# A change to a kernel

A Trainium2 kernel in raw Bass. Each change is traced through the code before it is run; then its result is given, and at the end why.

## The inputs

From the reference program:

~~~python
kernel_name = 'mk_prb_d1_jaxref_r8_d2275f'
_drawn_inputs = setup_inputs
def setup_inputs(seed: int=0):
    np.random.seed(seed)
    _w = jnp.asarray
    def _L0_attn_setup():
        import jax, jax.numpy as jnp
        import numpy as np
        B, S, E, H = (2, 256, 128, 8)
        DH = E // H
        F = DH // 2
        key = jax.random.key(seed)
        ks = jax.random.split(key, 7)
        sc = E ** (-0.5)
        return {'x': jax.random.normal(ks[0], (B, S, E), dtype=jnp.float32), 'Wq': jax.random.normal(ks[1], (E, E), dtype=jnp.float32) * sc, 'Wk': jax.random.normal(ks[2], (E, E), dtype=jnp.float32) * sc, 'Wv': jax.random.normal(ks[3], (E, E), dtype=jnp.float32) * sc, 'norm_w': jnp.ones((H, DH), dtype=jnp.float32), 'Wo': jax.random.normal(ks[4], (E, E), dtype=jnp.float32) * sc, 'bo': jnp.zeros((E,), dtype=jnp.float32), 'diff_weight': jnp.float32(0.2)}
    _L0_attn_in = _L0_attn_setup()
    def _L0_ffn_setup():
        import jax, jax.numpy as jnp
        import numpy as np
        D_MODEL, FF_DIM = (128, 256)
        N_SHARED, N_ROUTED, TOP_K = (1, 8, 2)
        BATCH, SEQ = (2, 256)
        key = jax.random.key(seed)
        ks = jax.random.split(key, 8)
        init = lambda k, shape: jax.random.normal(k, shape, jnp.float32) * 0.02
        x = jax.random.normal(ks[0], (BATCH, SEQ, D_MODEL), jnp.float32)
        Wg = init(ks[1], (D_MODEL, N_ROUTED))
        Ws1 = init(ks[2], (D_MODEL, FF_DIM))
        Ws3 = init(ks[3], (D_MODEL, FF_DIM))
        Ws2 = init(ks[4], (FF_DIM, D_MODEL))
        We1 = init(ks[5], (N_ROUTED, D_MODEL, FF_DIM))
        We3 = init(ks[6], (N_ROUTED, D_MODEL, FF_DIM))
        We2 = init(ks[7], (N_ROUTED, FF_DIM, D_MODEL))
        return {'x': x, 'Wg': Wg, 'Ws1': Ws1, 'Ws3': Ws3, 'Ws2': Ws2, 'We1': We1, 'We3': We3, 'We2': We2}
    _L0_ffn_in = _L0_ffn_setup()
    _d = {'L0_attn_x': _L0_attn_in['x'], 'L0_attn_Wq': _L0_attn_in['Wq'], 'L0_attn_Wk': _L0_attn_in['Wk'], 'L0_attn_Wv': _L0_attn_in['Wv'], 'L0_attn_norm_w': _L0_attn_in['norm_w'], 'L0_attn_Wo': _L0_attn_in['Wo'], 'L0_attn_bo': _L0_attn_in['bo'], 'L0_attn_diff_weight': _L0_attn_in['diff_weight'], 'L0_ffn_Wg': _L0_ffn_in['Wg'], 'L0_ffn_Ws1': _L0_ffn_in['Ws1'], 'L0_ffn_Ws3': _L0_ffn_in['Ws3'], 'L0_ffn_Ws2': _L0_ffn_in['Ws2'], 'L0_ffn_We1': _L0_ffn_in['We1'], 'L0_ffn_We3': _L0_ffn_in['We3'], 'L0_ffn_We2': _L0_ffn_in['We2']}
    _x0 = _d['L0_attn_x']
    _d['L0_attn_x'] = jax.random.normal(jax.random.fold_in(jax.random.key(seed), 1), (8, 512, 128), dtype=_x0.dtype)
    del _x0
    return _d
def setup_inputs(seed=0):
    import zlib
    import numpy as np
    out = dict(_drawn_inputs(seed))
    spreads = {'L0_attn_norm_w': (1.0, 0.2), 'L0_attn_bo': (0.0, 0.1)}
    factors = {'L0_ffn_Wg': 8.0,
     'L0_ffn_Ws1': 8.0,
     'L0_ffn_Ws3': 8.0,
     'L0_ffn_Ws2': 8.0,
     'L0_ffn_We1': 8.0,
     'L0_ffn_We3': 8.0,
     'L0_ffn_We2': 8.0}
    for name, (base, spread) in spreads.items():
        noise = np.random.default_rng([zlib.crc32(name.encode()), seed]).standard_normal(out[name].shape)
        drawn = base * np.exp(spread * noise) if base else spread * noise
        out[name] = jnp.asarray(drawn.astype(out[name].dtype))
    for name, factor in factors.items():
        out[name] = (out[name] * factor).astype(out[name].dtype)
    return out
~~~

## The kernel

This version passes the check below. Parts that the changes do not touch are left out, as marked.

~~~python
import concourse.bass as bass
from concourse import mybir
from contextlib import ExitStack
def differential_attention_moe_block(
    nc: bass.Bass,
    x_in: bass.AP,
    wqkv: bass.AP,
    wo: bass.AP,
    norm_w: bass.AP,
    bo: bass.AP,
    diff_weight: bass.AP,
    wgate: bass.AP,
    wexp: bass.AP,
    out: bass.AP,
):
    f32 = mybir.dt.float32
    f32r = mybir.dt.float32r
    bf16 = mybir.dt.bfloat16
    i32 = mybir.dt.int32
    ALU = mybir.AluOpType
    ACT = mybir.ActivationFunctionType
    AX = mybir.AxisListType.X
    BATCH, SEQ, D = x_in.shape
    P = 128
    H, DH, MAPS = 8, 16, 2
    FD = DH // MAPS
    HM = H * MAPS
    E = wgate.shape[1]
    FF = 256
    FC = FF // P
    TOPK, SHARED = 2, 1
    QT = SEQ // P
    NT = BATCH * QT
    PARTS, BAND, BANDS = 2, 32, 4
    STEP = PARTS * PARTS
    COLS = HM // BANDS
    HC = COLS // 2
    GROUPS = HM // 4
    QUADS = GROUPS * QT
    SLOTS = BATCH * QUADS
    SCALE = float(FD) ** -0.5
    LN_EPS, RMS_EPS = 1e-5, 2.0 ** -23
    VW, NP = 32, 12
    TOK = 256
    SH_TILES = BATCH * SEQ // TOK
    PIECES = BATCH * SEQ * TOPK // P + E
    RT_TILES = PIECES * P // TOK
    TILES = SH_TILES + RT_TILES
    ROWS = RT_TILES * TOK
    CMAX = BATCH * SEQ // P
    NW = 3
    POST = 7
    LEAD = 11
    RT_AT = [38 + 2 * r for r in range(RT_TILES)]
    SH_AT = [0, 2] + list(range(8, 36, 2))
    TILE_AT = sorted(SH_AT + RT_AT)
    LOAD_Y0 = RT_AT[-1] + 5
    COMBINE_AT = [SLOTS - LEAD + b for b in range(BATCH)]
    NORM_AT = [None, None] + [x - 13 for x in range(2, BATCH)]
    Z_AT = [-7, -3]
    PREFIX_AT = 4
    SCAT0 = 9
    FILLS, FILL_ROWS, FILL_EARLY = 12, 6, 6
    RING4 = 4 * (SLOTS - LEAD)
    W = D + 1
    NX = 4
    q_places, k_places = ((0, 1), (2, 3)), ((0, 2), (1, 3))
    TOKENS = BATCH * SEQ
    xs = nc.dram_tensor("xs", (ROWS, W), f32, kind="Internal").ap()
    yt = nc.dram_tensor("yt", (TOPK * TOKENS + P, D), f32, kind="Internal").ap()
    def tile_at(slot):
        return TILE_AT.index(slot) if slot in TILE_AT else None
    def routed(j):
        return RT_AT.index(TILE_AT[j]) if j is not None and TILE_AT[j] in RT_AT else None
    def shared(j):
        return SH_AT.index(TILE_AT[j]) if j is not None and TILE_AT[j] in SH_AT else None
    def tile_of(r):
        return TILE_AT.index(RT_AT[r])
    def weigh_at(slot):
        even = slot + 2 - slot % 2
        if slot % 2 == 0 or even >= SLOTS or tile_at(even) is not None:
            return even, 1
        return (even, 3) if even % 4 == 0 else (even + 1, 1)
    def rest(slot):
        return 3 if slot >= 0 and slot % 2 == 0 else 1
    def norm_at(slot):
        return NORM_AT.index(slot) if slot in NORM_AT else None
    ctx = ExitStack()
    with ctx:
        def sb(name, shape, dt=f32):
            return ctx.enter_context(nc.sbuf_tensor(name, shape, dt))
        def pb(name):
            return ctx.enter_context(nc.psum_tensor(name, [P, SEQ], f32))
        def sem(name):
            return ctx.enter_context(nc.semaphore(name))
        ident = sb("ident", [P, P])
        ident_b = sb("ident_b", [P, P], bf16)
# ... lines 98 to 113 left out
        xn = sb("xn", [P, NT, W])
# ... lines 115 to 144 left out
        def scratch(at, blocks):
            return wrt_all[:, at * NT * E:(at + blocks) * NT * E].rearrange("p (i e) -> p i e", e=E)
# ... lines 147 to 163 left out
        def y_rows(b):
            if b < BATCH // 2:
                at = TOPK * SEQ * b
                flat = xn[:, :, :].rearrange("p i d -> p (i d)")[:, at:at + TOPK * SEQ]
                return flat.rearrange("p (k t d) -> p k t d", k=TOPK, d=D)
            op = (qop[0] if b < BATCH - 2 else kop[0])[:, b % 2 * TOPK:b % 2 * TOPK + TOPK, :]
            return op.bitcast(f32).rearrange("p k (t d) -> p k t d", d=D)
        gbuf = [y_rows(b) for b in range(BATCH)]
        S = [pb(f"S{i}") for i in range(2)]
        ST = [pb(f"ST{i}") for i in range(2)]
        O = pb("O")
        F = [pb(f"F{i}") for i in range(3)]
        def st_bank(n):
            return ST[n % 2] if n < RING4 or n % 4 < 2 else S[n % 2]
        def s_bank(n):
            return S[n % 2] if n >= 4 * LEAD else (S[0], S[1], ST[0], ST[1], O)[n % 5]
        s_x = [sem(f"x_loaded{b}") for b in range(BATCH)]
        s_wqkv, s_small, s_wsh = sem("wqkv_loaded"), sem("small_loaded"), sem("wsh_loaded")
        s_id, s_idb, s_const, s_half, s_wo = sem("ident_set"), sem("ident_b_set"), sem("const_steps"), sem("half_set"), sem("wo_scaled")
        s_ones, s_v0, s_tri = sem("ones_set"), sem("v_set"), sem("tri_set")
        s_pz, s_fill, s_rset = sem("zero_rows_set"), sem("xs_filled"), sem("route_consts")
        s_ln, s_rstd, s_nb, s_xn, s_bias = sem("ln_steps"), sem("rstd_ready"), sem("nbias_ready"), sem("xn_ready"), sem("bias_added")
        s_xT, s_xTc, s_z, s_eg = sem("xT_ready"), sem("xT_copied"), sem("z_ready"), sem("gate_exp")
        s_wg0, s_zc, s_zt = sem("wg_zeroed"), sem("z_copied"), sem("z_turned")
        s_rt, s_pre, s_pc, s_sc = sem("route_steps"), sem("prefix_ready"), sem("prefix_copied"), sem("xs_scattered")
        s_q, s_k, s_v = sem("q_ready"), sem("k_ready"), sem("v_ready")
        s_q1, s_k1, s_qr, s_kr, s_vc = sem("q_hi"), sem("k_hi"), sem("q_lo"), sem("k_lo"), sem("v_copied")
        s_qf, s_kf = sem("q_full"), sem("k_full")
        s_lay = [sem("op_half0"), sem("op_half1")]
        s_s, s_mx, s_ms, s_mT, s_mc = sem("s_ready"), sem("max_done"), sem("max_parts"), sem("mT_ready"), sem("m_copied")
        s_ml = [sem("m_rows0"), sem("m_rows1")]
        s_st, s_p, s_av, s_oe = sem("st_ready"), sem("probs_ready"), sem("av_done"), sem("O_copied")
        s_ot, s_oc, s_inv, s_un = sem("oT_ready"), sem("o_all_ready"), sem("o_inv_ready"), sem("unpack_steps")
        s_ss, s_rms, s_nT, s_nc, s_pj, s_pd = sem("ss_steps"), sem("rms_ready"), sem("nT_ready"), sem("nT_copied"), sem("proj_ready"), sem("proj_added")
        s_wl = [sem(f"w_loaded{i}") for i in range(NW)]
        s_xl = [sem(f"xs_loaded{i}") for i in range(NX)]
        s_xt, s_xtc = sem("xsT_ready"), sem("xsT_copied")
        s_h1, s_h3, s_th, s_u, s_hid = sem("h1_ready"), sem("h3_ready"), sem("tanh_ready"), sem("u_ready"), sem("hid_ready")
        s_y, s_ysh, s_yc = sem("y_ready"), sem("shared_added"), sem("y_copied")
        s_ids = sem("row_ids_set")
        s_ys = [sem(f"y_scattered{i}") for i in range(2)]
        s_g = [sem(f"gathered{b}") for b in range(BATCH)]
        s_cmb, s_out = sem("combine_steps"), sem("out_stored")
        block = ctx.enter_context(nc.Block())
        LN_A = 9
        R_HOT, R_IDX, R_LOAD, R_STEPS = 14, 33, 36, 41
        R_DVE = {n: n for n in range(14)} | {19: 24, 20: 25} | {n: n + 3 for n in range(29, 41)}
        R_POOL = {n: 4 if n < 19 else 6 for n in (14, 15, 16, 17, 18, 21, 22, 23, 24, 25, 26, 27, 28)}
        def lay_part(engine, par, hf, src, parts, op, a, places):
            for r in places[a]:
                engine.dma_start(op[par][r::STEP, HC * hf:HC * hf + HC, :].bitcast(f32),
                                 parts[src, a, :].bitcast(f32)).then_inc(s_lay[hf], 16)
        @block.sync
        def _(sp):
            def load_x(b):
                sp.dma_start(base[:, QT * b:QT * b + QT, :], x_in[b].rearrange("(t p) d -> p t d", p=P)).then_inc(s_x[b], 16)
            def lay_q(b, hf):
                src = slice(64 * hf, 64 * hf + 64)
                sp.wait_ge(s_q1, b + 1)
                lay_part(sp, b % 2, hf, src, qparts, qop, 0, q_places)
                sp.wait_ge(s_qr, b + 1)
                lay_part(sp, b % 2, hf, src, qparts, qop, 1, q_places)
            def lay_k(b, hf):
                src = slice(64 * hf, 64 * hf + 64)
                sp.wait_ge(s_k1, b + 1)
                lay_part(sp, b % 2, hf, src, kparts, kop, 0, k_places)
                sp.wait_ge(s_kr, b + 1)
                lay_part(sp, b % 2, hf, src, kparts, kop, 1, k_places)
            def lay_half(b, hf):
                lay_q(b, hf)
                lay_k(b, hf)
            def lay_m(n):
                hf = n % 2
                sp.wait_ge(s_mc, n + 1)
                if n >= 2:
                    sp.wait_ge(s_st, 32 * (n - 1))
                for a in range(PARTS):
                    src = a * BANDS * HC
                    sp.dma_start(mop[a::BAND, HC * hf:HC * hf + HC, :].bitcast(f32),
                                 mrows[n % 2][src:src + BANDS * HC, :]).then_inc(s_ml[hf], 16)
            def load_tile(r):
                if r == 0:
                    sp.wait_ge(s_rt, R_LOAD)
                if r >= NW:
                    sp.wait_ge(s_y, tile_of(r - NW) + 1)
                for i in range(2):
                    e = sp.value_load(jidx[0:1, 2 * r + i:2 * r + i + 1], min_val=0, max_val=E - 1)
                    sp.dma_start(wrt[2 * (r % NW) + i][:, :], wexp[bass.ds(e, 1), :, :].rearrange("e p f -> (e p) f")).then_inc(s_wl[r % NW], 16)
                if r == 0:
                    sp.wait_ge(s_sc, 16 * TOPK * NT)
                if r >= NX:
                    sp.wait_ge(s_ys[1], 16 * (r - NX + 1))
                sp.dma_start(xst[r % NX][:, :, :], xs[TOK * r:TOK * r + TOK, :].rearrange("(s p) d -> p s d", p=P)).then_inc(s_xl[r % NX], 16)
            def load_y(b):
                if b == 0:
                    sp.wait_ge(s_ys[1], 16 * RT_TILES)
                if b == BATCH // 2:
                    sp.wait_ge(s_s, 4 * QUADS * (BATCH - 1))
                    sp.wait_ge(s_st, 4 * QUADS * (BATCH - 1))
                for k in range(TOPK):
                    at = TOKENS * k + SEQ * b
                    sp.dma_start(gbuf[b][:, k, :, :], yt[at:at + SEQ, :].rearrange("(t p) d -> p t d", p=P)).then_inc(s_g[b], 16)
            def store_out(n):
                sp.wait_ge(s_cmb, 8 * (n + 1))
                sp.dma_start(out[n].rearrange("(t p) d -> p t d", p=P), base[:, QT * n:QT * n + QT, :]).then_inc(s_out, 16)
            def store_last(h):
                n, t0 = BATCH - 1, 2 * h
                sp.wait_ge(s_pd, QT * n + t0 + 2)
                sp.dma_start(out[n, P * t0:P * t0 + 2 * P].rearrange("(t p) d -> p t d", p=P),
                             base[:, QT * n + t0:QT * n + t0 + 2, :]).then_inc(s_out, 16)
            def fill(n):
                sp.dma_start(xs.rearrange("(p n r) d -> n p r d", p=P, n=FILLS)[n],
                             xst[0][:, 0:1, :].to_broadcast([P, FILL_ROWS, W])).then_inc(s_fill, 16)
# ... lines 277 to 297 left out
            for slot in range(-LEAD, SLOTS + POST):
# ... lines 299 to 310 left out
                    lay_m(2 * b + 1)
                if s == 15 and 0 <= b + 1 < BATCH:
                    lay_m(2 * (b + 1))
                if 0 <= slot < FILLS - FILL_EARLY:
                    sp.wait_ge(s_st, 4 * slot + 1)
                    fill(FILL_EARLY + slot)
                r = routed(tile_at(slot + 3))
                if r is not None:
                    load_tile(r)
                if LOAD_Y0 <= slot < LOAD_Y0 + BATCH:
                    load_y(slot - LOAD_Y0)
                if slot - 1 in COMBINE_AT[:-1]:
                    store_out(COMBINE_AT.index(slot - 1))
            for h in range(2):
                store_last(h)
            sp.wait_ge(s_out, 16 * (BATCH + 1))
        def over(col, width):
            return col.unsqueeze(2).to_broadcast([col.shape[0], col.shape[1], width])
        @block.gpsimd
        def _(gp):
            G = nc.gpsimd
            G.memset(half[:, :], -0.5).then_inc(s_half, 1)
            G.memset(ident[:, :], 0.0).then_inc(s_id, 1)
            G.memset(ident_b[:, :], 0.0).then_inc(s_idb, 1)
            gp.wait_ge(s_id, 1)
            G.affine_select(out=ident[:, :], in_=ident[:, :], compare_op=ALU.not_equal, fill=1.0, base=0,
                            pattern=[[-1, P]], channel_multiplier=1).then_inc(s_id, 1)
            gp.wait_ge(s_idb, 1)
            G.affine_select(out=ident_b[:, :], in_=ident_b[:, :], compare_op=ALU.not_equal, fill=1.0, base=0,
                            pattern=[[-1, P]], channel_multiplier=1).then_inc(s_idb, 1)
            gp.wait_ge(s_half, 1)
            def ln_pow(b0, b1):
                gp.wait_ge(s_ln, LN_A * b1)
                at = slice(QT * b0, QT * b1)
                G.tensor_tensor(rstd[:, at], ve[:, at], half[:, 0:1].to_broadcast([P, QT * (b1 - b0)]), ALU.pow).then_inc(s_rstd, 1)
            def constants():
                gp.wait_ge(s_small, 16 * 5)
                G.tensor_scalar(omd[:, :], dw_col[:, :], -1.0, 1.0, ALU.mult, ALU.add).then_inc(s_const, 1)
                G.tensor_scalar(ndw[:, :], dw_col[:, :], -1.0, None, ALU.mult).then_inc(s_const, 1)
                gp.wait_ge(s_const, 2)
                G.tensor_tensor(wos[:, :], nw_col[:, :], omd[:, :], ALU.mult).then_inc(s_const, 1)
                G.tensor_scalar(bo_row[:, :], bo_row[:, :], omd[:, 0:1], None, ALU.mult).then_inc(s_const, 1)
                gp.wait_ge(s_const, 4)
                G.tensor_scalar(woT[:, :], woT[:, :], wos[:, 0:1], None, ALU.mult).then_inc(s_wo, 1)
            def add_bias(b):
                gp.wait_ge(s_xn, QT * (b + 1))
                rows = base[:, QT * b:QT * b + QT, :]
                G.tensor_tensor(rows, rows, bo_row[:, :].unsqueeze(1).to_broadcast([P, QT, D]), ALU.add).then_inc(s_bias, 1)
# ... lines 359 to 371 left out
                    gp.wait_ge(s_ss, (QT + 1) * (b - 1))
                both = o_sc[n % 2][:, :, :, :].rearrange("p t (h i) e -> p t h i e", i=MAPS)
                G.tensor_tensor(o_n[b % 2][:, :, 2 * DH * g:2 * DH * (g + 1)].rearrange("p t (h e) -> p t h e", h=2),
                                both[:, :, :, 0, :], both[:, :, :, 1, :], ALU.add).then_inc(s_un, 1)
            def rms_pow(b):
                gp.wait_ge(s_ss, (QT + 1) * (b + 1))
                G.tensor_tensor(o_ss[:, 2, :], o_ss[:, 1, :], half[:, :], ALU.pow).then_inc(s_rms, 1)
            def row_ids(k):
                if k:
                    gp.wait_ge(s_sc, 16 * NT * k)
                G.iota(xn[:, :, D:W].bitcast(i32), pattern=[[P, NT], [0, 1]], base=TOKENS * k, channel_multiplier=1).then_inc(s_ids, 1)
            def scatter(n):
                k, i = n // NT, n % NT
                if n == 0:
                    gp.wait_ge(s_fill, 16 * FILLS)
                    gp.wait_ge(s_rt, R_IDX)
                    gp.wait_ge(s_xn, NT)
                if i == 0:
                    row_ids(k)
                    gp.wait_ge(s_ids, k + 2)
                G.indirect_dma_start(xs[:, :], bass.IndirectOffsetOnAxis(ap=slot_i[:, k, i:i + 1], axis=0),
                                     xn[:, i, :], None).then_inc(s_sc, 16)
            def scatter_y(r, i):
                if i == 0:
                    gp.wait_ge(s_yc, r + 1)
                    gp.wait_ge(s_xl[r % NX], 16 * (r // NX + 1))
                    if r:
                        gp.wait_ge(s_ys[1], 16 * r)
                else:
                    gp.wait_ge(s_ys[0], 16 * (r + 1))
                G.indirect_dma_start(yt[:, :], bass.IndirectOffsetOnAxis(ap=xst[r % NX][:, i, D:W].bitcast(i32), axis=0),
                                     ysb[r % 2][:, i, :], None).then_inc(s_ys[i], 16)
            def route(n):
                gp.wait_ge(s_rt, n)
                if n == 14:
                    gp.wait_ge(s_pc, 1)
                if 14 <= n < 19:
                    a, c, d = scan[(n - 14) % 2], scan[(n - 13) % 2], 1 << (n - 14)
                    G.tensor_tensor(c[:, NT:2 * NT, :], a[:, NT:2 * NT, :], a[:, NT - d:2 * NT - d, :], ALU.add).then_inc(s_rt, 1)
                if 21 <= n < 24:
                    a, c, d = ecnt[(n - 21) % 2], ecnt[(n - 20) % 2], 1 << (n - 21)
                    G.tensor_tensor(c[:, E:2 * E], a[:, E:2 * E], a[:, E - d:2 * E - d], ALU.add).then_inc(s_rt, 1)
                if n == 24:
                    G.tensor_scalar(ebase[:, :], ecnt[1][:, E - 1:2 * E - 1], float(P), None, ALU.mult).then_inc(s_rt, 1)
                if n == 25:
                    G.tensor_tensor(cand[:, :, :], scan[1][:, NT - 1:2 * NT - 1, :],
                                    ebase[:, :].unsqueeze(1).to_broadcast([P, NT, E]), ALU.add).then_inc(s_rt, 1)
                if n == 26:
                    G.tensor_tensor(cand[:, :, :], pre[:, :, :], cand[:, :, :], ALU.add).then_inc(s_rt, 1)
                if n == 27:
                    G.tensor_tensor(hot1[:, :, :], hot1[:, :, :], cand[:, :, :], ALU.mult).then_inc(s_rt, 1)
                if n == 28:
                    G.tensor_tensor(hot2[:, :, :], hot2[:, :, :], cand[:, :, :], ALU.mult).then_inc(s_rt, 1)
# ... lines 425 to 438 left out
            G.memset(xst[0][:, 0, 0:D], 0.0).then_inc(s_pz, 1)
            G.iota(xst[0][:, 0, D:W].bitcast(i32), pattern=[[0, 1]], base=TOPK * TOKENS, channel_multiplier=1).then_inc(s_ids, 1)
            G.iota(step128[:, :], pattern=[[P, CMAX]], base=0, channel_multiplier=0,
                   allow_small_or_imprecise_dtypes=True).then_inc(s_rset, 1)
            G.iota(jrow[:, :], pattern=[[1, PIECES]], base=0, channel_multiplier=0,
                   allow_small_or_imprecise_dtypes=True).then_inc(s_rset, 1)
            for i in range(2):
                G.memset(scan[i][:, 0:NT, :], 0.0).then_inc(s_rset, 1)
                G.memset(ecnt[i][:, 0:E], 0.0).then_inc(s_rset, 1)
            constants()
# ... lines 449 to 452 left out
            for slot in range(-LEAD, SLOTS + POST):
                b, s = slot // QUADS, slot % QUADS
                x = slot + LEAD - 2
                if 0 <= x < BATCH:
                    add_bias(x)
                if s == 2 and 1 <= b < BATCH:
                    unpack(b - 1, 3)
                if s == (5 if b < BATCH else 3) and 1 <= b:
                    rms_pow(b - 1)
                if s in (6, 10, 14) and 0 <= b < BATCH:
                    unpack(b, (s - 6) // 4)
                for n in range(R_STEPS):
                    if R_POOL.get(n) == slot:
                        route(n)
                if slot >= SCAT0:
                    for i in range(2 + slot % 2):
                        if scat < TOPK * NT:
                            gp.wait_ge(s_mx, 4 * (slot + LEAD) + 1 + i)
                            scatter(scat)
                            scat += 1
                for i in (1, 0):
                    r = routed(tile_at(slot - 3 - i))
                    if r is not None:
                        scatter_y(r, i)
        @block.scalar
        def _(act):
            A = nc.scalar.activation
            def normalise(b):
                act.wait_ge(s_nb, b + 1 if b < 2 else b // 2 + 2)
                for i in range(QT * b, QT * b + QT):
                    A(xn[:, i, 0:D], base[:, i, :], ACT.Identity, bias=nbias[:, i:i + 1], scale=rstd[:, i:i + 1]).then_inc(s_xn, 1)
            def copy_xT(b):
                act.wait_ge(s_xT, b + 1)
                A(xT[:, b, :], (ST[1] if b == 1 else F[0])[:, :], ACT.Copy).then_inc(s_xTc, 1)
# ... lines 487 to 495 left out
            def copy_k(b):
                act.wait_ge(s_k, b + 1)
                if b >= 1:
                    act.wait_ge(s_lay[0], 16 * 8 * b)
                    act.wait_ge(s_lay[1], 16 * 8 * b)
                A(kparts[:, 0, :], F[2][:, :], ACT.Copy).then_inc(s_k1, 1)
                if b >= 1:
                    A(kparts[:, 1, :].bitcast(f32), F[2][:, :], ACT.Copy).then_inc(s_kf, 1)
            def copy_v(b):
                act.wait_ge(s_v, b + 1)
                if b == 0:
                    act.wait_ge(s_v0, 4)
                A(vop[b % 2][:, :, :, 0:DH], F[0 if b == 0 else 2][:, :].rearrange("p (t h e) -> p t h e", t=QT, h=H), ACT.Copy).then_inc(s_vc, 1)
            def copy_m(n):
                act.wait_ge(s_mT, n + 1)
                if n >= 2:
                    act.wait_ge(s_ml[n % 2], 32 * (n // 2))
                A(mrows[n % 2][:, :], F[2][0:PARTS * BANDS * HC, :], ACT.Copy).then_inc(s_mc, 1)
            def copy_O(b, g):
                n = GROUPS * b + g
                act.wait_ge(s_av, QT * (n + 1))
                if n >= 2:
                    act.wait_ge(s_ot, n - 1)
                A(oT[n % 2][:, :], O[:, :], ACT.Copy).then_inc(s_oe, 1)
            def copy_o(b, g):
                n = GROUPS * b + g
                act.wait_ge(s_ot, n + 1)
                if n >= 2:
                    act.wait_ge(s_un, 3 * (n - 2) + 2)
                A(o_all[n % 2][:, :, :, :], F[2][:, :].rearrange("p (t j c) -> p t j c", t=QT, j=4)[:, :, :, 0:DH + 1],
                  ACT.Copy).then_inc(s_oc, 1)
            def copy_nT(b):
                act.wait_ge(s_nT, b + 1)
                if b >= 1:
                    act.wait_ge(s_pj, b)
                A(nT[:, :], F[2][:, :], ACT.Copy).then_inc(s_nc, 1)
            def copy_xsT(r):
                act.wait_ge(s_xt, r + 1)
                if r >= 2:
                    act.wait_ge(s_h3, tile_of(r - 2) + 1)
                A(xsT[r % 2][:, :], F[0][:, 0:TOK], ACT.Copy).then_inc(s_xtc, 1)
            def tanh_half(j):
                act.wait_ge(s_h1, j + 1)
                if j >= 2:
                    act.wait_ge(s_y, j - 1)
                A(hid[j % 2][:, :, :].rearrange("p c t -> p (c t)"), F[0][:, :], ACT.Tanh, scale=0.5).then_inc(s_th, 1)
            def copy_y(r):
                act.wait_ge(s_y, tile_of(r) + 1)
                if r >= 2:
                    act.wait_ge(s_ys[1], 16 * (r - 1))
                A(ysb[r % 2][:, :, :].rearrange("p s d -> p (s d)"), F[2][:, 0:TOK], ACT.Copy).then_inc(s_yc, 1)
            def exp_tile(slot, k):
                n = 4 * slot + k
                act.wait_ge(s_st, n + 1)
                if n >= NP:
                    act.wait_ge(s_av, slot - 2)
                A(probs[:, n % NP, :], st_bank(n)[:, :], ACT.Exp, scale=SCALE).then_inc(s_p, 1)
            def copy_z(g):
                act.wait_ge(s_z, g + 1)
                if g:
                    act.wait_ge(s_zt, g)
                A(nT[:, :], F[1][:, :], ACT.Copy).then_inc(s_zc, 1)
            def gate_exp(g):
                act.wait_ge(s_zt, g + 1)
                rows = eg[:, NT // 2 * g:NT // 2 * (g + 1), :].rearrange("p (j t) e -> p j t e", t=QT)
                A(rows, F[1][:, :].rearrange("p (t j e) -> p j t e", t=QT, j=4)[:, :, :, 0:E], ACT.Exp, scale=-1.0).then_inc(s_eg, 1)
            def copy_prefix():
                act.wait_ge(s_pre, 1)
                act.wait_ge(s_rset, 6)
                A(wrt_all[:, 7 * NT * E:9 * NT * E], F[0][:, :], ACT.Copy).then_inc(s_pc, 1)
            normalise(0)
            copy_xT(0)
# ... lines 568 to 624 left out
        def _(dve):
            V = nc.vector
# ... lines 627 to 635 left out
            def ln_bias(n, b0, b1):
                dve.wait_ge(s_rstd, n)
                at = slice(QT * b0, QT * b1)
                V.scalar_tensor_tensor(out=nbias[:, at], in0=mv[:, at, 0], scalar=-1.0, in1=rstd[:, at],
                                       op0=ALU.mult, op1=ALU.mult).then_inc(s_nb, 1)
            def residue_q(b):
                dve.wait_ge(s_q1, b + 1)
                if b >= 1:
                    dve.wait_ge(s_qf, b)
                full = F[1][:, :] if b == 0 else qparts[:, 1, :].bitcast(f32)
                V.tensor_tensor(qparts[:, 1, :], full, qparts[:, 0, :].bitcast(f32), ALU.subtract).then_inc(s_qr, 1)
            def residue_k(b):
                dve.wait_ge(s_k1, b + 1)
                if b >= 1:
                    dve.wait_ge(s_kf, b)
                full = F[2][:, :] if b == 0 else kparts[:, 1, :].bitcast(f32)
                V.tensor_tensor(kparts[:, 1, :], full, kparts[:, 0, :].bitcast(f32), ALU.subtract).then_inc(s_kr, 1)
            def route(n):
# ... lines 654 to 667 left out
                if n in (4, 10):
                    V.tensor_tensor(cand[:, :, :], cand[:, :, :], rank[:, :].unsqueeze(1).to_broadcast([P, NT, E]), ALU.mult).then_inc(s_rt, 1)
                if n == 6:
                    V.tensor_tensor(hot1[:, :, :], cand[:, :, :], over(rank1, E), ALU.is_equal).then_inc(s_rt, 1)
# ... lines 672 to 688 left out
                if n == 37:
                    V.tensor_scalar(total, total, 2.0 * (SHARED + TOPK), None, ALU.mult).then_inc(s_rt, 1)
                if n == 38:
                    V.reciprocal(inv, total).then_inc(s_rt, 1)
# ... lines 693 to 716 left out
            def row_max(slot, k):
                n = 4 * slot + k
                q, hf = slot % QUADS, slot // 8 % 2
                dve.wait_ge(s_s, n + 1)
                if slot % 8 == 0 and k == 0 and slot >= 16:
                    dve.wait_ge(s_ms, 3 * (slot // 8 - 1))
                V.reduce_max(rowmax[hf][:, (k + 2) % BANDS, q // QT % HC, q % QT:q % QT + 1], s_bank(n)[:, :], AX).then_inc(s_mx, 1)
            def max_parts(n, i):
                hf = n % 2
                m = rowmax[hf][:, :, :, :].rearrange("p j c t -> p t j c")
                if i == 0:
                    dve.wait_ge(s_mx, 32 * (n + 1))
                    if n >= 2:
                        dve.wait_ge(s_mT, n - 1)
# ... lines 731 to 737 left out
            def gate_u(j):
                dve.wait_ge(s_th, j + 1)
                V.scalar_tensor_tensor(out=hid[j % 2][:, :, :].rearrange("p c t -> p (c t)"),
                                       in0=hid[j % 2][:, :, :].rearrange("p c t -> p (c t)"), scalar=1.0, in1=F[0][:, :],
                                       op0=ALU.add, op1=ALU.mult).then_inc(s_u, 1)
            def gate_hid(j):
                dve.wait_ge(s_u, j + 1)
                dve.wait_ge(s_h3, j + 1)
                V.tensor_tensor(hid[j % 2][:, :, :].rearrange("p c t -> p (c t)"), F[1][:, :],
                                hid[j % 2][:, :, :].rearrange("p c t -> p (c t)"), ALU.mult).then_inc(s_hid, 1)
            def add_shared(j, i):
                dve.wait_ge(s_y, j + 1)
                dve.wait_ge(s_bias, i // 2 + 1)
                rows = base[:, 2 * i:2 * i + 2, :].rearrange("p s d -> p (s d)")
                V.scalar_tensor_tensor(out=rows, in0=F[2][:, 0:TOK], scalar=0.5 / (SHARED + TOPK), in1=rows,
                                       op0=ALU.mult, op1=ALU.add).then_inc(s_ysh, 1)
            def inverse(b, g):
                n = GROUPS * b + g
                dve.wait_ge(s_oc, n + 1)
                if n >= 2:
                    dve.wait_ge(s_un, 3 * (n - 2) + 2)
                V.reciprocal(o_inv[n % 2][:, :, :], o_all[n % 2][:, :, :, DH]).then_inc(s_inv, 1)
# ... lines 760 to 773 left out
            def squares(b):
                dve.wait_ge(s_un, 3 * GROUPS * (b + 1))
                if b >= 1:
                    dve.wait_ge(s_rms, b)
                for t in range(QT):
                    if b or t:
                        dve.wait_ge(s_ss, (QT + 1) * b + t)
                    V.tensor_tensor_reduce(out=sq[:, :], in0=o_n[b % 2][:, t, :], in1=o_n[b % 2][:, t, :], scale=1.0, scalar=0.0,
                                           op0=ALU.mult, op1=ALU.add, accum_out=o_ss[:, 0, t:t + 1]).then_inc(s_ss, 1)
                dve.wait_ge(s_ss, (QT + 1) * b + QT)
                V.tensor_scalar(o_ss[:, 1, :], o_ss[:, 0, :], 1.0 / D, RMS_EPS, ALU.mult, ALU.add).then_inc(s_ss, 1)
            def add_proj(b):
                dve.wait_ge(s_pj, b + 1)
                dve.wait_ge(s_rms, b + 1)
                dve.wait_ge(s_ysh, 2 * (b + 1))
                if b == BATCH - 1:
                    dve.wait_ge(s_cmb, 8 * (b + 1))
                for t in range(QT):
                    row = base[:, QT * b + t, :]
                    V.scalar_tensor_tensor(out=row, in0=F[1][:, t * P:(t + 1) * P], scalar=o_ss[:, 2, t:t + 1], in1=row,
                                           op0=ALU.mult, op1=ALU.add).then_inc(s_pd, 1)
            def combine(b):
                dve.wait_ge(s_g[b], 16 * TOPK)
                dve.wait_ge(s_rt, R_STEPS)
                dve.wait_ge(s_ysh, 2 * (b + 1))
                if b < BATCH - 1:
                    dve.wait_ge(s_pd, QT * (b + 1))
                for k in range(TOPK):
                    for t in range(QT):
                        if k:
                            dve.wait_ge(s_cmb, 8 * b + t + 1)
                        row = base[:, QT * b + t, :]
                        V.scalar_tensor_tensor(out=row, in0=gbuf[b][:, k, t, :], scalar=wts[:, k, QT * b + t:QT * b + t + 1],
                                               in1=row, op0=ALU.mult, op1=ALU.add).then_inc(s_cmb, 1)
# ... lines 808 to 823 left out
            for slot in range(-LEAD, SLOTS + POST):
# ... lines 825 to 832 left out
                for k in range(4):
# ... lines 834 to 845 left out
                    if k == 1:
                        if s == 4 and 1 <= b < BATCH:
                            squares(b - 1)
                        if s == 8 and 1 <= b < BATCH:
                            add_proj(b - 1)
                        if slot == -LEAD:
                            ln_bias(5, 6, 8)
                        if slot == -8:
# ... lines 854 to 859 left out
                    if k == 3:
                        if s == 1 and b >= 1:
                            inverse(b - 1, 3)
                        if s == 1 and b == BATCH:
                            unpack_last()
                        if s in (5, 9, 13) and 0 <= b < BATCH:
                            inverse(b, (s - 5) // 4)
                        if s == 2 and b == BATCH:
                            squares(b - 1)
                        if s == 4 and b == BATCH:
                            add_proj(b - 1)
                        if slot in COMBINE_AT:
                            combine(COMBINE_AT.index(slot))
        @block.tensor
        def _(pe):
            mm, tr = nc.tensor.matmul, nc.tensor.transpose
            free = [None, None, None]
            END = SLOTS + 1
            def claim(f, s_done, value):
                if free[f] is not None:
                    pe.wait_ge(*free[f])
                free[f] = (s_done, value)
                return F[f]
            def keep_busy(n):
                for _ in range(n):
                    mm(O[:, 0:P], ident_b[:, :], ident_b[:, :], start=True, stop=True)
            def do_xT(b):
                bank = ST[1] if b == 1 else claim(0, s_xTc, b + 1)
                pe.wait_ge(s_xn, QT * (b + 1))
                for t in range(QT):
                    last = tr(bank[:, t * P:(t + 1) * P], xn[:, QT * b + t, 0:D], ident[:, :])
                last.then_inc(s_xT, 1)
            def do_q(b):
                bank = claim(1, s_qr, 1) if b == 0 else claim(1 if b == 1 else 2, s_qf, b)
                pe.wait_ge(s_xTc, b + 1)
                mm(bank[:, :], wqkvT[:, 0, :], xT[:, b, :], start=True, stop=True).then_inc(s_q, 1)
            def do_k(b):
                bank = claim(2, s_kr, 1) if b == 0 else claim(2, s_kf, b)
                mm(bank[:, :], wqkvT[:, 1, :], xT[:, b, :], start=True, stop=True).then_inc(s_k, 1)
            def do_v(b):
                bank = claim(0 if b == 0 else 2, s_vc, b + 1)
                for t in range(QT):
                    last = mm(bank[:, t * P:(t + 1) * P], xT[:, b, t * P:(t + 1) * P], wqkvT[:, 2, :], start=True, stop=True)
                last.then_inc(s_v, 1)
            def do_z(g):
                bank = claim(1, s_zc, g + 1)
                pe.wait_ge(s_xTc, 4 * (g + 1))
                for j in range(4):
                    last = mm(bank[VW * j:VW * (j + 1), :], wg[:, :], xT[:, 4 * g + j, :], start=True, stop=True, tile_position=(0, VW * j))
                last.then_inc(s_z, 1)
            def turn_z(g):
                bank = claim(1, s_eg, g + 1)
                pe.wait_ge(s_zc, g + 1)
                for t in range(QT):
                    last = tr(bank[:, t * P:(t + 1) * P], nT[:, t * P:(t + 1) * P], ident[:, :])
                last.then_inc(s_zt, 1)
            def do_prefix():
                bank = claim(0, s_pc, 1)
                pe.wait_ge(s_tri, 3)
                pe.wait_ge(s_rt, R_HOT)
                h = hot[:, :, :].rearrange("p i e -> p (i e)")
                mm(bank[:, 0:NT * E], ones_w[:, :], h, start=True, stop=True)
                mm(bank[:, NT * E:2 * NT * E], tri[:, :], h, start=True, stop=True).then_inc(s_pre, 1)
            def do_mT(n):
                bank = claim(2, s_mc, n + 1)
                pe.wait_ge(s_ms, 3 * n + 3)
                for t in range(QT):
                    last = tr(bank[0:PARTS * BANDS * HC, t * P:(t + 1) * P],
                              mparts[n % 2][:, t, :, :, :].rearrange("p a j c -> p (a j c)").bitcast(f32), ident[:, :])
                last.then_inc(s_mT, 1)
            def do_oT(b, g):
                n = GROUPS * b + g
                bank = claim(2, s_oc, n + 1)
                pe.wait_ge(s_oe, n + 1)
                for t in range(QT):
                    last = tr(bank[:, t * P:(t + 1) * P], oT[n % 2][:, t * P:(t + 1) * P], ident[:, :])
                last.then_inc(s_ot, 1)
            def do_nT(b):
                bank = claim(2, s_nc, b + 1)
                pe.wait_ge(s_un, 3 * GROUPS * (b + 1))
                for t in range(QT):
                    last = tr(bank[:, t * P:(t + 1) * P], o_n[b % 2][:, t, :], ident[:, :])
                last.then_inc(s_nT, 1)
            def do_proj(b):
                bank = claim(1, s_pd, QT * (b + 1))
                if b == 0:
                    pe.wait_ge(s_wo, 1)
                pe.wait_ge(s_nc, b + 1)
                for t in range(QT):
                    last = mm(bank[:, t * P:(t + 1) * P], nT[:, t * P:(t + 1) * P], woT[:, :], start=True, stop=True)
                last.then_inc(s_pj, 1)
            def score_max(slot, k):
                n = 4 * slot + k
                b, q, hf = slot // QUADS, slot % QUADS, slot // 8 % 2
                if slot % 8 == 0 and k == 0:
                    pe.wait_ge(s_lay[hf], 16 * 8 * (b + 1))
                if n >= 4 * LEAD + 2:
                    pe.wait_ge(s_mx, n - 1)
                elif n >= 4 * LEAD:
                    pe.wait_ge(s_mx, n - 3)
                elif n >= 5:
                    pe.wait_ge(s_mx, n - 4)
                c, t, at = q // QT, q % QT, (k + 2) % BANDS * BAND
                mm(s_bank(n)[:, :], qop[b % 2][at:at + BAND, c, t * P:(t + 1) * P], kop[b % 2][at:at + BAND, c, :],
                   start=True, stop=True, tile_position=(at, 0)).then_inc(s_s, 1)
            def score_exp(slot, k):
                n = 4 * slot + k
# ... lines 967 to 973 left out
                elif n >= RING4 + 2:
                    pe.wait_ge(s_mx, 4 * SLOTS)
                elif n >= 2:
                    pe.wait_ge(s_p, n - 1)
                else:
                    pe.wait_ge(s_mx, 4 * LEAD - 1 + n)
                c, t, at = q // QT, q % QT, k * BAND
                mm(st_bank(n)[:, :], kop[b % 2][at:at + BAND, c, t * P:(t + 1) * P], qop[b % 2][at:at + BAND, c, :],
                   start=True, stop=False, tile_position=(at, 0))
            def subtract_max(slot, k):
                n, c, at = 4 * slot + k, slot % QUADS // QT, k * BAND
                mm(st_bank(n)[:, :], ones_r[at:at + PARTS, :], mop[at:at + PARTS, c, :],
                   start=False, stop=True, tile_position=(at, 0)).then_inc(s_st, 1)
            def weigh(slot):
                b, g, t = slot // QUADS, slot % QUADS // QT, slot % QT
                if t == 0 and g == 0:
                    pe.wait_ge(s_vc, b + 1)
                if t == 0 and slot:
                    pe.wait_ge(s_oe, slot // QT)
                for j in range(4):
                    n = 4 * slot + j
                    pe.wait_ge(s_p, n + 1)
                    last = mm(O[VW * j:VW * (j + 1), :], vop[b % 2][:, t, (4 * g + j) // MAPS, :], probs[:, n % NP, :],
                              start=(t == 0), stop=(t == QT - 1), tile_position=(0, VW * j))
                last.then_inc(s_av, 1)
            def weights(j, i):
                r = routed(j)
                return wsh if r is None else wrt[2 * (r % NW) + i]
            def tokens(j):
                r, i = routed(j), shared(j)
                if r is None:
                    return xT[:, i // 2, i % 2 * TOK:i % 2 * TOK + TOK]
                return xsT[r % 2][:, :]
            def do_xsT(r):
                bank = claim(0, s_xtc, r + 1)
                pe.wait_ge(s_xl[r % NX], 16 * (r // NX + 1))
                for i in range(2):
                    last = tr(bank[:, i * P:(i + 1) * P], xst[r % NX][:, i, 0:D], ident[:, :])
                last.then_inc(s_xt, 1)
# ... lines 1013 to 1044 left out
            def other(slot):
                b, s = slot // QUADS, slot % QUADS
                if s == 1 and b >= 1:
                    do_oT(b - 1, 3)
                if s == 3 and b >= 1:
                    do_nT(b - 1)
                if s in (5, 9, 13) and 0 <= b < BATCH:
                    do_oT(b, (s - 5) // 4)
                if s == 6 and 0 <= b < BATCH:
                    do_mT(2 * b + 1)
                if s == 14 and 0 <= b + 1 < BATCH:
                    do_mT(2 * (b + 1))
                if s == 8 and 2 <= b + 2 < BATCH:
                    do_q(b + 2)
                if s == 10 and 2 <= b + 2 < BATCH:
                    do_k(b + 2)
                if s == 12 and 1 <= b + 1 < BATCH:
                    do_v(b + 1)
            pe.wait_ge(s_idb, 2)
            keep_busy(115)
            pe.wait_ge(s_id, 2)
            do_xT(0)
            pe.wait_ge(s_wqkv, 16)
            do_q(0)
            do_k(0)
            do_xT(1)
            do_q(1)
            do_k(1)
            do_v(0)
            pe.wait_ge(s_small, 16 * 5)
            for slot in range(-LEAD, SLOTS + POST):
                b, s = slot // QUADS, slot % QUADS
                for k in range(4):
                    if slot < 0 and k == 0:
                        for i in range(4):
                            score_max(slot + LEAD, i)
                    if slot >= 0 and k % 2 == 1:
                        for i in (k - 1, k):
                            if slot < SLOTS:
                                score_exp(slot, i)
                        for i in (k - 1, k):
                            if slot + LEAD < SLOTS:
                                score_max(slot + LEAD, i)
                        for i in (k - 1, k):
                            if slot < SLOTS:
                                subtract_max(slot, i)
                    for i in (slot - 2, slot - 1):
                        if 0 <= i < SLOTS and weigh_at(i) == (slot, k):
                            weigh(i)
                    if k == 1:
                        if s == (8 if b < BATCH else 4) and b >= 1:
                            do_proj(b - 1)
                        if slot == PREFIX_AT:
                            do_prefix()
                    j = tile_at(slot)
                    if j is not None and k == 3:
                        up(j, 0)
                    j = tile_at(slot - 1)
                    if j is not None and k == 1:
                        up(j, 1)
                    if k == rest(slot):
                        x = norm_at(slot - 2)
                        if x is not None:
                            do_xT(x)
                        other(slot)
                        if slot == END:
                            keep_busy(28)
                        if slot == END + 2:
                            keep_busy(10)
                    if k == 3:
                        if slot in Z_AT:
                            do_z(Z_AT.index(slot))
                        if slot - 1 in Z_AT:
                            turn_z(Z_AT.index(slot - 1))
                        r = routed(tile_at(slot + 1))
                        if r is not None:
                            do_xsT(r)
                        j = tile_at(slot - 1)
                        if j is not None:
                            down(j)
def kernel(**inputs):
    import numpy as np
    import concourse.bacc as bacc
    from concourse.bass_utils import run_bass_kernel_spmd
# ... lines 1129 to 1146 left out
    for name, value in laid.items():
        a = np.ascontiguousarray(value)
        arrays[f"in_{name}"] = a
        args.append(nc.dram_tensor(f"in_{name}", a.shape, mybir.dt.from_np(a.dtype), kind="ExternalInput").ap())
    args.append(nc.dram_tensor("out_x", x.shape, mybir.dt.float32, kind="ExternalOutput").ap())
# ... lines 1152 to 1155 left out
~~~

## The check

Each version is built for the chip and then run in the instruction-level simulator with its race detector on. The run must end, and the outputs must be finite and agree with the reference within bounds. A version can fail by a data race, a semaphore race, a deadlock, NaN or inf, wrong values, a read of memory that it has not written, or a refusal by the build. The simulator fills memory that was never written with NaN and refuses most reads of bytes that still belong to an earlier tile.

## Change 1, to the kernel above

~~~diff
--- before.py
+++ after.py
@@ -51,11 +51,11 @@
     NW = 3
     POST = 7
     LEAD = 11
-    RT_AT = [38 + 2 * r for r in range(RT_TILES)]
-    SH_AT = [0, 2] + list(range(8, 36, 2))
+    RT_AT = [44 + 2 * r for r in range(RT_TILES)]
+    SH_AT = [0, 2, 8, 10, 12, 14, 18, 20, 24, 26, 30, 34, 38, 116, 120, 124]
     TILE_AT = sorted(SH_AT + RT_AT)
     LOAD_Y0 = RT_AT[-1] + 5
-    COMBINE_AT = [SLOTS - LEAD + b for b in range(BATCH)]
+    COMBINE_AT = [LOAD_Y0 + 2 + b for b in range(BATCH - 1)] + [SLOTS - 1]
     NORM_AT = [None, None] + [x - 13 for x in range(2, BATCH)]
     Z_AT = [-7, -3]
     PREFIX_AT = 4
@@ -185,7 +185,7 @@
         s_ln, s_rstd, s_nb, s_xn, s_bias = sem("ln_steps"), sem("rstd_ready"), sem("nbias_ready"), sem("xn_ready"), sem("bias_added")
         s_xT, s_xTc, s_z, s_eg = sem("xT_ready"), sem("xT_copied"), sem("z_ready"), sem("gate_exp")
         s_wg0, s_zc, s_zt = sem("wg_zeroed"), sem("z_copied"), sem("z_turned")
-        s_rt, s_pre, s_pc, s_sc = sem("route_steps"), sem("prefix_ready"), sem("prefix_copied"), sem("xs_scattered")
+        s_rt, s_pre, s_pc, s_sc = sem("route_steps"), sem("prefix_ready"), sem("prefix_copied"), [sem(f"xs_scattered{i}") for i in range(2)]
         s_q, s_k, s_v = sem("q_ready"), sem("k_ready"), sem("v_ready")
         s_q1, s_k1, s_qr, s_kr, s_vc = sem("q_hi"), sem("k_hi"), sem("q_lo"), sem("k_lo"), sem("v_copied")
         s_qf, s_kf = sem("q_full"), sem("k_full")
@@ -250,7 +250,8 @@
                     e = sp.value_load(jidx[0:1, 2 * r + i:2 * r + i + 1], min_val=0, max_val=E - 1)
                     sp.dma_start(wrt[2 * (r % NW) + i][:, :], wexp[bass.ds(e, 1), :, :].rearrange("e p f -> (e p) f")).then_inc(s_wl[r % NW], 16)
                 if r == 0:
-                    sp.wait_ge(s_sc, 16 * TOPK * NT)
+                    for i in range(2):
+                        sp.wait_ge(s_sc[i], 16 * TOPK * NT // 2)
                 if r >= NX:
                     sp.wait_ge(s_ys[1], 16 * (r - NX + 1))
                 sp.dma_start(xst[r % NX][:, :, :], xs[TOK * r:TOK * r + TOK, :].rearrange("(s p) d -> p s d", p=P)).then_inc(s_xl[r % NX], 16)
@@ -317,9 +318,10 @@
                 r = routed(tile_at(slot + 3))
                 if r is not None:
                     load_tile(r)
-                if LOAD_Y0 <= slot < LOAD_Y0 + BATCH:
-                    load_y(slot - LOAD_Y0)
-                if slot - 1 in COMBINE_AT[:-1]:
+                if LOAD_Y0 <= slot < LOAD_Y0 + BATCH // 2:
+                    load_y(2 * (slot - LOAD_Y0))
+                    load_y(2 * (slot - LOAD_Y0) + 1)
+                if slot - 1 in COMBINE_AT:
                     store_out(COMBINE_AT.index(slot - 1))
             for h in range(2):
                 store_last(h)
@@ -378,7 +380,8 @@
                 G.tensor_tensor(o_ss[:, 2, :], o_ss[:, 1, :], half[:, :], ALU.pow).then_inc(s_rms, 1)
             def row_ids(k):
                 if k:
-                    gp.wait_ge(s_sc, 16 * NT * k)
+                    for i in range(2):
+                        gp.wait_ge(s_sc[i], 16 * NT // 2 * k)
                 G.iota(xn[:, :, D:W].bitcast(i32), pattern=[[P, NT], [0, 1]], base=TOKENS * k, channel_multiplier=1).then_inc(s_ids, 1)
             def scatter(n):
                 k, i = n // NT, n % NT
@@ -389,8 +392,10 @@
                 if i == 0:
                     row_ids(k)
                     gp.wait_ge(s_ids, k + 2)
+                if n >= 2:
+                    gp.wait_ge(s_sc[n % 2], 16 * (n // 2))
                 G.indirect_dma_start(xs[:, :], bass.IndirectOffsetOnAxis(ap=slot_i[:, k, i:i + 1], axis=0),
-                                     xn[:, i, :], None).then_inc(s_sc, 16)
+                                     xn[:, i, :], None).then_inc(s_sc[n % 2], 16)
             def scatter_y(r, i):
                 if i == 0:
                     gp.wait_ge(s_yc, r + 1)
@@ -465,9 +470,9 @@
                     if R_POOL.get(n) == slot:
                         route(n)
                 if slot >= SCAT0:
-                    for i in range(2 + slot % 2):
+                    for i in range(2):
                         if scat < TOPK * NT:
-                            gp.wait_ge(s_mx, 4 * (slot + LEAD) + 1 + i)
+                            gp.wait_ge(s_mx, 4 * (slot + LEAD) + 1 + 2 * i)
                             scatter(scat)
                             scat += 1
                 for i in (1, 0):
@@ -868,8 +873,9 @@
                             squares(b - 1)
                         if s == 4 and b == BATCH:
                             add_proj(b - 1)
-                        if slot in COMBINE_AT:
-                            combine(COMBINE_AT.index(slot))
+                        for i in range(BATCH):
+                            if COMBINE_AT[i] == slot:
+                                combine(i)
         @block.tensor
         def _(pe):
             mm, tr = nc.tensor.matmul, nc.tensor.transpose
@@ -880,9 +886,11 @@
                     pe.wait_ge(*free[f])
                 free[f] = (s_done, value)
                 return F[f]
-            def keep_busy(n):
+            def keep_busy(n, f=None):
+                if f is not None and free[f] is not None:
+                    pe.wait_ge(*free[f])
                 for _ in range(n):
-                    mm(O[:, 0:P], ident_b[:, :], ident_b[:, :], start=True, stop=True)
+                    mm((O if f is None else F[f])[:, 0:P], ident_b[:, :], ident_b[:, :], start=True, stop=True)
             def do_xT(b):
                 bank = ST[1] if b == 1 else claim(0, s_xTc, b + 1)
                 pe.wait_ge(s_xn, QT * (b + 1))
@@ -1072,12 +1080,15 @@
             do_k(1)
             do_v(0)
             pe.wait_ge(s_small, 16 * 5)
+            keep_busy(40)
             for slot in range(-LEAD, SLOTS + POST):
                 b, s = slot // QUADS, slot % QUADS
                 for k in range(4):
                     if slot < 0 and k == 0:
                         for i in range(4):
                             score_max(slot + LEAD, i)
+                        if -LEAD <= slot < -2:
+                            keep_busy(8, 2)
                     if slot >= 0 and k % 2 == 1:
                         for i in (k - 1, k):
                             if slot < SLOTS:
@@ -1088,6 +1099,8 @@
                         for i in (k - 1, k):
                             if slot < SLOTS:
                                 subtract_max(slot, i)
+                    if k == 1 and RT_AT[-1] < slot < SLOTS and slot % 4 in (2, 3):
+                        keep_busy(6, 0)
                     for i in (slot - 2, slot - 1):
                         if 0 <= i < SLOTS and weigh_at(i) == (slot, k):
                             weigh(i)
@@ -1107,6 +1120,10 @@
                         if x is not None:
                             do_xT(x)
                         other(slot)
+                        if -LEAD + 2 < slot < -1:
+                            keep_busy(8, 2)
+                        if slot == -1:
+                            keep_busy(28, 2)
                         if slot == END:
                             keep_busy(28)
                         if slot == END + 2:
@@ -1116,6 +1133,10 @@
                             do_z(Z_AT.index(slot))
                         if slot - 1 in Z_AT:
                             turn_z(Z_AT.index(slot - 1))
+                        if RT_AT[-1] < slot < SLOTS and slot % 4 in (2, 3):
+                            keep_busy(6, 0)
+                        if -LEAD <= slot < -2:
+                            keep_busy(8, 2)
                         r = routed(tile_at(slot + 1))
                         if r is not None:
                             do_xsT(r)
~~~

### Trace

1. Hunks in order.
 - Constants: `RT_AT`, `SH_AT` and `COMBINE_AT` move.
 - `s_sc` becomes two semaphores; the waits in `load_tile` and `row_ids` follow.
 - SP: `load_y` goes in pairs; the store condition loses `[:-1]`.
 - `scatter` gains a wait on scatter n-2, and Pool issues two per slot.
 - DVE: the combine lookup becomes a loop over `BATCH`.
 - `keep_busy` takes a bank index. New calls write O, F[2] (negative slots) and F[0] (slots after the last routed tile).

2. Sizes: BATCH 8, SEQ 512, D 128, so QT 4, NT 32, QUADS 16, SLOTS 128. PIECES = 64 + 8 = 72 and RT_TILES = 36. `RT_AT` runs 44..114. `SH_AT` has 16 entries, as SH_TILES requires, and none equals an `RT_AT` slot. All tiles lie on even slots at least two apart, so `up` and `down` of one tile finish issue before the next. LOAD_Y0 = 119. COMBINE_AT = 121..127, then 127.

3. Does anything index by the old positions? `tile_of`, `routed` and `shared` all search the lists. The weight ring: `load_tile(r)` waits `s_y >= tile_of(r-3)+1`. For r=3 (slot 50) it is issued on SP at slot 47, and tile 44's `down` is issued at (45,3). The last, r=35, is issued at SP slot 111 and needs the tile at 108. No cycle.

4. Two scatter semaphores. Scatter 0 adds to `s_sc[0]`, 1 to `s_sc[1]`; scatter 2 waits `s_sc[0] >= 16`, 3 waits `s_sc[1] >= 16`, 63 waits `s_sc[1] >= 496`. Each semaphore thus has one DMA in flight, so partial increments of two DMAs cannot mix. `row_ids(1)` waits `16*32//2*1` = 256 on both, exactly scatters 0..31, before iota rewrites the id column of `xn`. `load_tile(0)` waits `16*2*32//2` = 512 on both, exactly all 64.

5. Are all 64 issued in time? Two per slot from 9 ends at slot 40. SP reaches `load_tile(0)` at slot 41 and PE wants `s_xl[0]` at (43,3). Pool at slot 40 waits `s_mx >= 4*51+3` = 207, score 206, issued by PE at (40,3). Nothing there depends on slot 41, so no loop forms.

6. Weigh order. Newly empty even slots include 16, 22 and 28. At 16: `weigh(15)` goes to (16,3), `weigh(14)` was at (16,1), `weigh(16)` is at (18,1). At 22: `weigh(21)` goes to (23,1) and `weigh(22)` to (24,1). Order stays monotone. Does the 12-entry `probs` ring hold? `exp_tile` of slot s waits `s_av >= s-2`, i.e. weigh(s-3), issued by slot s-1 at the latest. It holds.

7. Late shared tiles. Shared 13 at 116 completes batch 6: `down` is issued at (117,3). `add_proj(6)` at DVE slot 120 waits `s_ysh >= 14`. Shared 15 at 124 has `down` at (125,3), and `combine(7)` at 127 waits `s_ysh >= 16`. The exact slots of `add_shared` are left out. `add_proj(5)` at 104 needs 12, met by tiles 0..11, the last at slot 34. All `xT` blocks are transposed by `do_xT` by slot -4 and written by `copy_xT`. Whether `wsh` or `xT` shares storage with something late stands in omitted declarations.

8. Gathers. `load_y(0)` at SP slot 119 waits `s_ys[1] >= 16*36`. Pool issues tile 35's two scatters at slots 117 and 118, the second after `s_ys[0]`, and each increasing r chains on the previous, so all y rows have landed. `load_y(4)` at slot 121 waits `s_s` and `s_st >= 448`, ending batches 0..6, hence the last even user of `qop[0]`/`kop[0]`. Batch 7 uses index 1. Pairs b=0..3 fill the `xn` region after the token scatters and transposes that read it.

9. Combines and stores. `combine(0..6)` run at 121..127, then `combine(7)`. SP at slots 122..128 evaluates `COMBINE_AT.index(slot-1)`; for 127 it returns 6, so batch 7 is not stored twice. Does batch 7 still get out? `store_last` does it after `s_pd`. Increments: 7 + 2 = 9 = BATCH + 1. `combine(6)` waits `s_pd >= 28`, from slot 120. `add_proj(7)` at 132 waits `s_cmb >= 64`.

10. `keep_busy(40)` into O sits before the first score. O has no earlier reader, and score 4 is its first real writer, on the same queue. Its operands are bf16 SBUF and its output fp32 PSUM of 128 columns: legal.

11. `keep_busy(8, 2)` at slot -11 waits `free[2]` = (`s_kf`, 1) from `do_k(1)`. That follows `copy_k(1)` on ACT, whose two reads of F[2] complete in FIFO order, so the write is safe. `copy_k(1)` needs `s_lay` 128 in both halves, i.e. batch 0 layouts, made from q/k parts already computed. Could ACT hold `copy_k(1)` behind `copy_xT(2)`, whose transpose PE issues only at slot -9? The ACT startup is left out; a dependency that way would hang.

12. At slot -2, `do_mT(0)` sets `free[2]` to (`s_mc`, 1), and the filler right behind waits for it at k=1, while `turn_z(1)` is issued at k=3. If ACT emits `gate_exp(1)` (waiting `s_zt >= 2`) ahead of `copy_m(0)`, PE and ACT wait on each other. The printed code puts `lay_m(0)` at SP slot -1 but omits the ACT order. Not closed, not proved. Slot -1's filler waits the same value.

13. `keep_busy(6, 0)` runs at slots 115, 118, 119, 122, 123, 126, 127. At (115,1) it precedes `up(j,1)` of tile 114. `up` is omitted; `tanh_half` and `gate_u` read F[0] after `s_h1`, and `gate_hid` alone needs `s_h3`. If `up(j,0)` makes h1 and claims F[0] until `s_u`, the filler needs tanh and `gate_u` without later PE work. Scores 0 and 1 of slot 115 and of 126 are already issued by then. A tanh or `gate_u` placed behind k=2 would hang; placement is omitted. Tiles 116, 120 and 124 have issued `down` before their fillers.

14. Do filler `start=True` matmuls damage an open accumulation? The PSUM page of the Trainium skill says `first_mm` clears written bits across the bank and quadrants, not data. Fillers on F[0] and F[2] follow the wait for the claimed group's consumer, so no finished data is lost; `down` uses F[2], where no filler runs at those slots.

15. Weighing. Scatter, gather, combine and store counts all close. The riskiest new accesses are the filler writes to F[2] and F[0], closed against a race by `pe.wait_ge(*free[f])`. What remains is a possible hang from those earlier waits, at slots -11, -2 and 115, resting on unseen ACT and DVE order. With no fault in printed lines, the forecast is a pass, with deadlock as the main alternative.

Verdict before the run: it passes the check (chance of passing: 70 in 100).

### Result

The version passed the check. It also gave the right result on a Trainium2 chip.

## Why change 1 passed

A near version failed with a semaphore race:

~~~text
SemaphoreRace: Pool (I-1625) waits for semaphore $137 xs_scattered >= 16, which can be met by Pool (I-1611) (incremented it to 16) and also by Pool (I-1615) (incremented it to 32): on hardware the wait may pass after either.
~~~

From that version to this one:

~~~diff
--- before.py
+++ after.py
@@ -186,5 +186,5 @@
         s_xT, s_xTc, s_z, s_eg = sem("xT_ready"), sem("xT_copied"), sem("z_ready"), sem("gate_exp")
         s_wg0, s_zc, s_zt = sem("wg_zeroed"), sem("z_copied"), sem("z_turned")
-        s_rt, s_pre, s_pc, s_sc = sem("route_steps"), sem("prefix_ready"), sem("prefix_copied"), sem("xs_scattered")
+        s_rt, s_pre, s_pc, s_sc = sem("route_steps"), sem("prefix_ready"), sem("prefix_copied"), [sem(f"xs_scattered{i}") for i in range(2)]
         s_q, s_k, s_v = sem("q_ready"), sem("k_ready"), sem("v_ready")
         s_q1, s_k1, s_qr, s_kr, s_vc = sem("q_hi"), sem("k_hi"), sem("q_lo"), sem("k_lo"), sem("v_copied")
@@ -251,5 +251,6 @@
                     sp.dma_start(wrt[2 * (r % NW) + i][:, :], wexp[bass.ds(e, 1), :, :].rearrange("e p f -> (e p) f")).then_inc(s_wl[r % NW], 16)
                 if r == 0:
-                    sp.wait_ge(s_sc, 16 * TOPK * NT)
+                    for i in range(2):
+                        sp.wait_ge(s_sc[i], 16 * TOPK * NT // 2)
                 if r >= NX:
                     sp.wait_ge(s_ys[1], 16 * (r - NX + 1))
@@ -380,5 +381,6 @@
             def row_ids(k):
                 if k:
-                    gp.wait_ge(s_sc, 16 * NT * k)
+                    for i in range(2):
+                        gp.wait_ge(s_sc[i], 16 * NT // 2 * k)
                 G.iota(xn[:, :, D:W].bitcast(i32), pattern=[[P, NT], [0, 1]], base=TOKENS * k, channel_multiplier=1).then_inc(s_ids, 1)
             def scatter(n):
@@ -392,7 +394,7 @@
                     gp.wait_ge(s_ids, k + 2)
                 if n >= 2:
-                    gp.wait_ge(s_sc, 16 * (n - 1))
+                    gp.wait_ge(s_sc[n % 2], 16 * (n // 2))
                 G.indirect_dma_start(xs[:, :], bass.IndirectOffsetOnAxis(ap=slot_i[:, k, i:i + 1], axis=0),
-                                     xn[:, i, :], None).then_inc(s_sc, 16)
+                                     xn[:, i, :], None).then_inc(s_sc[n % 2], 16)
             def scatter_y(r, i):
                 if i == 0:
~~~

The easiest place to break was the new throttle in `scatter`, which lets two scatters be in flight. In the near version both raised one `s_sc`. Before scatter 2, the wait `gp.wait_ge(s_sc, 16 * (n - 1))` asks for 16 while scatters 0 and 1 may both be running. The message names this case: a wait for `xs_scattered >= 16` can be met by I-1611 or by I-1615.

The rule comes from the message and from the Trainium skill's DMA page. Engines finish independently, so two DMAs in flight on one semaphore can fill each other's count.

Here `gp.wait_ge(s_sc[n % 2], 16 * (n // 2))` puts even and odd scatters on separate semaphores. Scatter 2 needs `s_sc[0] >= 16`, which only scatter 0 can give. Scatter 4 needs 32, from 0 and 2, and scatter 2 was issued after 0 had landed. Scatter 63 needs `s_sc[1] >= 496`.

The totals split evenly: 256 on each in `row_ids(1)`, 512 on each in `load_tile(0)`.

The kernel before the change also had one semaphore. It was safe there because its only waits were for everything issued so far: 512 before the second set began, and 1024 at the end.

The trace in hindsight. Step 4 decided it: one DMA in flight per semaphore, so "partial increments of two DMAs cannot mix". That is the property the near version lacked. Recounted: scatters fill slots 9 to 40, `LOAD_Y0` is 119, combines run at 121 to 127 and again at 127, and stores give 7 + 2 = 9 increments.

Steps 11, 12 and 13 left possible hangs at slots -11, -2 and 115, resting on left-out ACT and DVE order. The run ended in the simulator and on the chip, so the left-out order does not close those cycles. Step 7 likewise left the `add_shared` slots and the storage of `wsh` and `xT` open; the correct result settles these for this version.

To carry over. When a change adds a wait that limits DMAs in flight, check that every DMA on the same semaphore that the wait does not count is ordered after the wait or after the increments that it counts. With two in flight, alternate two semaphores and recount every older wait on the total.
